# A change to a kernel

A Trainium2 kernel in raw Bass. Each change is traced through the code before it is run; then its result is given, and at the end why.

## The inputs

From the reference program:

~~~python
kernel_name = 'mk_flamingo_gated_d2_seqx_r4_74d05b'
~~~

The reference program's inputs, by name, type and shape:

~~~text
x: float32 [8, 256, 256]
ctx_512: float32 [8, 120, 128]
g_xattn: float32 [2]
g_ffn: float32 [2]
L0_xattn_Wq: float32 [256, 256]
L0_xattn_bq: float32 [256]
L0_xattn_Wk: float32 [128, 256]
L0_xattn_bk: float32 [256]
L0_xattn_Wv: float32 [128, 256]
L0_xattn_bv: float32 [256]
L0_ffn_gate_w: float32 [12, 256]
L0_ffn_expert_bias: float32 [12]
L0_ffn_w1: float32 [8, 512, 256]
L0_ffn_w2: float32 [8, 256, 512]
L1_xattn_Wq: float32 [256, 256]
L1_xattn_bq: float32 [256]
L1_xattn_Wk: float32 [128, 256]
L1_xattn_bk: float32 [256]
L1_xattn_Wv: float32 [128, 256]
L1_xattn_bv: float32 [256]
L1_xattn_Wo: float32 [256, 256]
L1_xattn_bo: float32 [256]
L1_ffn_weight: float32 [256, 256]
L1_ffn_bias: float32 [256]
~~~

## The kernel

This version passes the check below. Parts that the changes do not touch are left out, as marked.

~~~python
import itertools
from contextlib import ExitStack
import concourse.bass as bass
import numpy as np
from concourse import mybir
ALU = mybir.AluOpType
ACT = mybir.ActivationFunctionType
AX = mybir.AxisListType.X
F32, F32R, BF16, F16, I32 = (mybir.dt.float32, mybir.dt.float32r, mybir.dt.bfloat16, mybir.dt.float16,
                             mybir.dt.int32)
P = 128
B, S, D = 8, 256, 256
LK = 120
U = S // P
TILES = B * U
XP = D + 2
KP = LK + 12
VP = D + 12
C = D // P
E_ALL, E_FFN, FF = 12, 8, 512
# ... lines 21 to 26 left out
BLOCKS = 2 * TILES + E_FFN - 1
PAIRS = (BLOCKS + 1) // 2
Y_ROWS, ZEROS = 1 + 2 * TILES * P + 2 * P, 4 * CHUNK
HEADS, DK = 16, 16
NB = 4
# ... lines 32 to 57 left out
def build(nc, x, ctxT, wq0T, wk0, wv0, bq0, bk0, bv0, gateT, gbias, wmoe, wq1, wk1, wv1, wo1,
          bq1, bk1, bv1, bo1, wfT, bf, gains, c_ident, c_tri, c_count, c_token, c_head, out):
    ctx = ExitStack()
    with ctx:
        HB = B // 2 * LK
        def sb(name, shape, dt=F32, stack=ctx):
            return stack.enter_context(nc.sbuf_tensor(name, shape, dt))
        def sem(name):
            return ctx.enter_context(nc.semaphore(name))
        two = [ctx.enter_context(nc.psum_tensor(f"two{i}", [P, 1024], F32)) for i in range(4)]
        bank = [two[i // 2][:, i % 2 * 512:i % 2 * 512 + 512] for i in range(8)]
# ... lines 69 to 113 left out
        wq1_sb = sb("wq1_sb", [P, C, D])
        bo1_sb = sb("bo1_sb", [2, D])
# ... lines 116 to 127 left out
        before = sb("before", [P, E_FFN + 1, E_FFN + 1], F32, con)
# ... lines 129 to 135 left out
        lim2 = sb("lim2", [P, BLOCKS + 4], F32, con)
# ... lines 137 to 159 left out
        prob = sb("prob", [P, 2, U * LK], F32, att)
# ... lines 161 to 170 left out
        first = sb("first", [P, 2, E_FFN + 1], F32, rt)
# ... lines 172 to 182 left out
        onecol = sb("onecol", [P, TILES, BLOCKS, 2], F16, rt)
        tokcol = sb("tokcol", [P, TILES, BLOCKS, 2], F16, rt)
        cmp = sb("cmp", [P, BLOCKS + 4, 2 * E_FFN], F32, rt)
        blk = sb("blk", [P, BLOCKS + 4], F32, rt)
        blks = sb("blks", [P, 2, PAIRS], F32, rt)
        spare = sb("spare", [P, 2], F32, rt)
        second = sb("second", [P, BLOCKS], F32, rt)
        unused = sb("unused", [P, BLOCKS], F32, rt)
# ... lines 191 to 197 left out
        th = sb("th", [P, FF], F32, ex_)
        gate = sb("gate", [P, 2, FF], F32, ex_)
        gh = sb("gh", [P, 2, FF], F32R, ex_)
        gl = sb("gl", [P, 2, FF], F32R, ex_)
# ... lines 202 to 206 left out
        kpart = sb("kpart", [P, 2, C * LK])
        pad0 = sb("pad0", [P, 2 * XP - 2 * C * LK])
# ... lines 209 to 215 stand in the diff
        ql = sb("ql", [P, 2, C, S], F32R)
        xT2 = sb("xT2", [P, C, S])
# ... lines 218 to 226 left out
        xn_sb = sb("xn_sb", [P, TILES * D])
        one2 = sb("one2", [2, P], F32R)
# ... lines 229 to 237 stand in the diff
        mean3 = sb("mean3", [P, 2, U, 2])
        var3 = sb("var3", [P, 2, U])
# ... lines 240 to 246 stand in the diff
        rsum2 = sb("rsum2", [P, C, HEADS])
        att_o = sb("att_o", [P, C, U, P])
        oT = sb("oT", [P, C, S])
        amx = sb("amx", [P, B + 2])
# ... lines 251 to 260 left out
        sxn = sb("sxn", [P, P], F32R)
        zf = sb("zf", [P, 2, 2 * D], BF16)
# ... lines 263 to 270 stand in the diff
        (merge_pe, merge_act, merge_dve, kq_done, kq_ok, v0_done, v0_ok) = sems(
            "merge_pe merge_act merge_dve kq_done kq_ok v0_done v0_ok")
# ... lines 273 to 275 left out
        (xT_done, xT_copied, spread_ok, scores_done, max_done, exp_done, probT_done, probT_copied, pv_done, x1_done,
         gsum_done, gate_ok0, wvT_done, wvT_kept, wvg_done, vg_ok, var0_ok, rstd0_ok, var1_ok, rstd1_ok) = sems(
# ... lines 278 to 280 left out
        split_h, split_l = sems("split_h split_l")
        (pairs_ok, rank_done, dif_ok, ex_ok, onerow_ok, onerow_used, slots_done, slots_kept, blocks_kept, goals_kept, iota_ok, zeroed) = sems(
            "pairs_ok rank_done dif_ok ex_ok onerow_ok onerow_used slots_done slots_kept blocks_kept goals_kept iota_ok "
            "zeroed")
        (xq_ok, xgT_done, xh_ok, xl_ok, h_done, th_ok, gate_ok, g_done, gh_ok, gl_ok, y_done, y_kept) = sems(
            "xq_ok xgT_done xh_ok xl_ok h_done th_ok gate_ok g_done gh_ok gl_ok y_done y_kept")
        (x2_ok, st2_ok, var2_ok, rstd2_ok, xn2_ok, xt_done, xt_ok, q_done, q_ok, ql_ok, kp_ok, know_ok, v_ok,
         sel_ok, s_done, max_ok, nmx_ok, nt_done, nmT_ok, st_done, e_ok, pv_done2, vT_ok, w_done, o_ok, ot_done, oT_ok,
         bo_ok, bv_done, wo_done, x3_ok, var3_ok, rstd3_ok, xn3_ok, amax_ok, vT_last, xc3_last, rowmax_ok,
         y_first) = sems(
            "x2_ok st2_ok var2_ok rstd2_ok xn2_ok xt_done xt_ok q_done q_ok ql_ok kp_ok know_ok v_ok sel_ok "
            "s_done max_ok nmx_ok nt_done nmT_ok st_done e_ok pv_done2 vT_ok w_done o_ok ot_done oT_ok bo_ok bv_done wo_done "
            "x3_ok var3_ok rstd3_ok xn3_ok amax_ok vT_last xc3_last rowmax_ok "
            "y_first")
        (red_ok, red_done, scale_ok, scale2_ok, one2_ok, sxn_ok, wf8_ok, ym_ok, yf_ok, yt_ok, y8_done, y8T_ok, acc_done,
         zf_ok, of_ok) = sems(
# ... lines 297 to 331 left out
        X_LOADS = ((0, 1), (1, 4), (4, 6), (6, 8))
        def x_load(b):
            return next(k for k, (lo, hi) in enumerate(X_LOADS) if lo <= b < hi)
        def x_here(eng, b):
            lo, hi = X_LOADS[x_load(b)]
            eng.wait_ge(x_in[x_load(b)], 16 * (hi - lo))
# ... lines 338 to 372 left out
        def _(sp):
            xv = x.rearrange("(b p u) n -> p b u n", p=P, u=U)
            x4 = x_sb[:].rearrange("p (b u n) -> p b u n", b=B, u=U)[:, :, :, 0:D]
            sp.dma_start(ctxT_sb[:], ctxT).then_inc(ctx_in, 16)
            sp.dma_start(x4[:, 0], xv[:, 0]).then_inc(x_in[0], 16)
            sp.dma_start(gate_sb[:, :, 0:E_ALL], gateT).then_inc(gate_in, 16)
            sp.dma_start(gbias_sb[:], gbias.partition_broadcast(P)).then_inc(gate_in, 16)
            sp.wait_ge(wq_in, 32)
# ... lines 381 to 383 left out
            for m in range(LOADS):
# ... lines 385 to 392 left out
                if m == 0:
                    for b in range(4, B):
                        sp.dma_start(x4[:, b], xv[:, b]).then_inc(x_in[x_load(b)], 16)
                    for dst, src in late:
                        sp.dma_start(dst, src).then_inc(con_in, 16)
                    sp.dma_start(bv1_sb[:], bv1.rearrange("o (c p) -> p (o c)", p=P),
                                 allow_slow_non_contiguous=True).then_inc(con_in, 16)
            sp.dma_start(wf_sb[:], wfT).then_inc(wf_in, 16)
# ... lines 401 to 406 left out
            for dst, src in ((wq1_sb, wq1), (bq1_sb, bq1), (wo1_sb, wo1)):
                sp.dma_start(dst[:], src).then_inc(l1_in, 16)
            sp.dma_start(bo1_sb[:], bo1.partition_broadcast(2)).then_inc(l1_in, 16)
# ... lines 410 to 414 left out
            sp.wait_ge(y_done, BLOCKS)
            sp.dma_start(bf_sb[:], bf.partition_broadcast(3)).then_inc(wf_in, 16)
            for k in range(2):
                sp.wait_ge(y_stored[k], 16 * ((BLOCKS + 1 - k) // 2))
# ... lines 419 to 428 left out
        def _(pool):
            pool.dma_start(ident[:], c_ident).then_inc(id_in, 16)
            pool.dma_start(gains_sb[:], gains.partition_broadcast(P)).then_inc(cst_in, 16)
            pool.dma_start(tri[:], c_tri).then_inc(cst_in, 16)
            pool.dma_start(count[:], c_count).then_inc(cst_in, 16)
            pool.dma_start(token[:], c_token).then_inc(cst_in, 16)
            pool.dma_start(kmask[:], c_head).then_inc(cst_in, 16)
# ... lines 436 to 446 left out
            def root0(k):
                lo, hi = ROOTS0[k]
# ... lines 449 to 451 left out
                pool.tensor_tensor(std0[:, lo:hi, :], var0[:, lo:hi, :], rstd0[:, lo:hi, :], ALU.mult).then_inc(rstd0_ok, 1)
            def root1(k):
                lo, hi = ROOTS1[k]
# ... lines 455 to 460 left out
            def low(n):
                pool.wait_ge(split_h, n + 1)
                c = cols(n, CHUNK)
                pool.tensor_tensor(wl[:, c], wl[:, c].bitcast(F32), wh[:, c], ALU.subtract).then_inc(split_l, 1)
# ... lines 465 to 519 left out
            def split_keys(b):
# ... lines 521 to 523 left out
                pool.tensor_tensor(kpart[:, 1], kt1[:, cols(b, C * LK)], kpart[:, 0], ALU.subtract).then_inc(kp_ok, 1)
# ... lines 525 to 528 left out
            pool.wait_ge(goals_kept, 1)
            pool.wait_ge(zeroed, 16 * ZERO_LOADS)
            for n in range(BLOCKS):
# ... lines 532 to 540 stand in the diff
            pool.memset(vnow[:, :, :, DK + 1:2 * DK], 0.0)
            pool.memset(vnow[:, :, :, DK:DK + 1], 1.0)
            values_of(0)
# ... lines 544 to 551 left out
        def _(act):
            for dst, src in ((wk0_sb, wk0), (bk0_sb, bk0)):
                act.dma_start(dst[:], src).then_inc(wk_in, 16)
            for dst, src in ((wq0_sb, wq0T), (bq0_sb, bq0)):
                act.dma_start(dst[:], src).then_inc(wq_in, 16)
            act.dma_start(wv0_sb[:], wv0).then_inc(wv_in, 16)
            act.dma_start(bv0_sb[:], bv0.partition_broadcast(P)).then_inc(wv_in, 16)
# ... lines 559 to 561 left out
            def gains_of():
                act.wait_ge(cst_in, IN_CST)
# ... lines 564 to 579 left out
            def spread_std(b):
                if b == 0:
                    act.wait_ge(id_in, 16)
# ... lines 583 to 694 left out
            act.wait_ge(con_in, IN_CON)
# ... lines 696 to 716 left out
            def gh_of(i, k):
                wait(act, g_done, 2 * i + k + 1)
                wait(act, y_done, 2 * i + k - 1)
                nc.scalar.activation(gh[:, k, :], bank[4 + k][:], ACT.Copy).then_inc(gh_ok, 1)
            def keep_y(i, k):
                wait(act, y_done, 2 * i + k + 1)
                wait(act, y_stored[k], 16 * i)
                nc.scalar.activation(y_sb[:, k, :], bank[6 + k][:, 0:D], ACT.Copy).then_inc(y_kept, 1)
            def slot(i, k):
                if live(i, k, 4):
                    xh_of(*ahead_of(i, k, 4))
                if live(i, k, 5):
                    norm_of(*ahead_of(i, k, 5))
                if live(i, k, 3):
                    th_of(*ahead_of(i, k, 3))
                if live(i, k, 0):
                    keep_y(i, k)
                if live(i, k, 2):
                    gh_of(*ahead_of(i, k, 2))
            def pair(i):
                slot(i, 0)
                slot(i, 1)
# ... lines 739 to 755 left out
            def mask_keys(b):
                act.wait_ge(kp_ok, b + 1)
                wait(act, st_done, 2 * (b - 1))
                for k in range(2):
                    ins = nc.scalar.activation(know[:, b % 2, :, k, :], kpart[:].rearrange("p s (c k) -> p (s c) k", c=C),
                                               ACT.Copy, scale=kmask[:, k:k + 1])
                ins.then_inc(know_ok, 1)
            def copy_q(b):
                act.wait_ge(q_done, b + 1)
                wait(act, st_done, 2 * (b - 1))
                for m in range(C):
                    ins = nc.scalar.activation(qh[:, b % 2, m, :], query_bank(b)[:, m * S:(m + 1) * S], ACT.Identity,
                                               bias=bq1_sb[:, m:m + 1])
                ins.then_inc(q_ok, 1)
# ... lines 770 to 800 left out
            def scale_last():
                act.wait_ge(rstd3_ok, B)
                act.wait_ge(xc3_last, U)
                act.wait_ge(rowmax_ok, 1)
                for u in range(U):
# ... lines 806 to 829 stand in the diff
            copy_values(0, 0)
            norm2(2)
            for t in range(3, B + 2):
                if 0 <= t - 3:
                    copy_values(t - 3, 1)
                if t - 1 < B:
                    copy_xT2(t - 1)
                    mask_keys(t - 1)
# ... lines 838 to 845 left out
                if t - 1 < B:
                    copy_q(t - 1)
# ... lines 848 to 899 left out
            rescale(6)
            rescale(7)
# ... lines 902 to 907 stand in the diff
                for u in range(U):
                    ins = dve.bn_stats(stat_t[:, u, :], tile_of(b, u))
# ... lines 910 to 915 left out
            def stats0(b):
                x_here(dve, b)
                spreads(b, stat0, mean0)
                dve.tensor_reduce(var0[:, b, :], mean0[:, b, :, 1:3], AX, ALU.add).then_inc(var0_ok, 1)
            def sum_queries():
                dve.wait_ge(wq_in, 32)
# ... lines 922 to 929 left out
            def copy_biases():
                dve.wait_ge(merge_pe, BIASES)
                dve.tensor_copy(biases[:], bank[1][:, 0:C + 2]).then_inc(merge_dve, 1)
            def scale_values():
                dve.wait_ge(wv_in, 32)
# ... lines 935 to 937 left out
            def values_by_gate():
                dve.wait_ge(wvg_done, 1)
                own.mark(dve.tensor_scalar(bvg[:, D:VP], bank[4][:, E_ALL:2 * E_ALL], gain[:, 0:1], None, ALU.mult))
                dve.tensor_scalar(vg[:, D:VP], bank[4][:, 0:E_ALL], gain[:, 0:1], None, ALU.mult).then_inc(vg_ok, 1)
                own.settle()
# ... lines 943 to 945 left out
            def centre_gate():
                dve.wait_ge(gsum_done, 1)
                at = kq[:, :, 0:C * KP].rearrange("p b (c k) -> p b c k", k=KP)[:, :, :, LK:KP]
                total = bank[2][:, 0:E_ALL].unsqueeze(1).to_broadcast([P, B, E_ALL])
                for c in range(C):
                    own_gate = gate_sb[:, c, 0:E_ALL].unsqueeze(1).to_broadcast([P, B, E_ALL])
                    ins = dve.scalar_tensor_tensor(at[:, :, c, :], total, 2.0 / D, own_gate, ALU.mult, ALU.add)
                ins.then_inc(gate_ok0, 1)
            def max0_of(b):
                dve.wait_ge(scores_done, b + 1)
                wait(dve, exp_done, b - 1)
                at = bank[6 + b % 2][:, 0:U * KP].rearrange("p (u k) -> p u k", u=U)
# ... lines 958 to 964 left out
            def add_x1(b):
                dve.wait_ge(pv_done, b + 1)
                at = two[1][:].rearrange("p (u n) -> p u n", u=U)
# ... lines 968 to 972 left out
                for u in range(U):
                    ins = dve.scalar_tensor_tensor(tile_of(b, u), at[:, u, 0:D], rsum[:, u:u + 1], tile_of(b, u), ALU.mult,
# ... lines 975 to 982 left out
            def then(ins):
                own.mark(ins)
                own.settle()
            def wide(ap, n):
                return ap.unsqueeze(2).to_broadcast([P, ap.shape[1], n])
            def over(ap, n):
                return ap.unsqueeze(1).to_broadcast([P, n, ap.shape[1]])
            def logits_of(lo, hi):
                dve.wait_ge(gate_in, 32)
                dve.wait_ge(rstd1_ok, root_of(hi - 1, ROOTS1))
                t, n = slice(U * lo, U * hi), U * (hi - lo)
                then(dve.tensor_tensor(logits[:, t, :], logits[:, t, :], wide(x3[:, t, D], E_ALL), ALU.mult))
                then(dve.tensor_tensor(logits[:, t, :], logits[:, t, :], over(gbias_sb[:, 0:E_ALL], n), ALU.add))
            def highest(k, src):
                then(dve.tensor_reduce(top[:, k], src, AX, ALU.max))
            def mark_highest(k, src):
                then(dve.tensor_tensor(marked, src, wide(top[:, k], E_ALL), ALU.is_equal))
                then(dve.scalar_tensor_tensor(marked, marked, -64.0, over(count[:, 0:E_ALL], TILES), ALU.mult, ALU.add))
            def keep_first(k):
                then(dve.tensor_reduce(pick[:], marked, AX, ALU.min))
                then(dve.tensor_tensor(hot[:, k], marked, wide(pick[:], E_ALL), ALU.is_equal))
            def leave():
                then(dve.scalar_tensor_tensor(logits, hot[:, 0], -3.0e38, logits, ALU.mult, ALU.add))
            stats0(0)
# ... lines 1007 to 1018 stand in the diff
            dve.memset(before[:, E_FFN, E_FFN:E1], 1.0)
            dve.memset(part[:, 0, E_FFN:E1], -float(P))
            dve.memset(part[:, 1, E_FFN:E1], 0.0)
            dve.tensor_scalar(block0[:], count[:, 0:E_FFN], float(P), None, ALU.mult)
# ... lines 1023 to 1028 stand in the diff
            stats0(5)
            max0_of(1)
            stats0(6)
# ... lines 1032 to 1034 left out
            stats0(7)
# ... lines 1036 to 1072 left out
            dve.tensor_tensor(dif[:], top[:, 1, :], top[:, 0, :], ALU.subtract).then_inc(dif_ok, 1)
# ... lines 1074 to 1084 left out
            dve.tensor_tensor(place[:], ranks, over(block0[:], TILES), ALU.add)
            then(dve.tensor_tensor(ahead[:], part[:].unsqueeze(2).to_broadcast([P, 2, E1, E1]),
                                   before[:].unsqueeze(1).to_broadcast([P, 2, E1, E1]), ALU.mult))
            then(dve.tensor_reduce(first[:], ahead[:], AX, ALU.add))
            dve.tensor_tensor(move1[:], first[:, 0, 0:E_FFN], to_1[:], ALU.add)
            then(dve.scalar_tensor_tensor(move2[:], first[:, 1, 0:E_FFN], first[:, 0, E_FFN:E1], first[:, 0, 0:E_FFN], ALU.add,
                                          ALU.subtract))
            dve.scalar_tensor_tensor(over1[:], ranks, float(P), over(move1[:], TILES), ALU.is_ge, ALU.mult)
            then(dve.scalar_tensor_tensor(over2[:], ranks, 2.0 * P, over(move2[:], TILES), ALU.is_ge, ALU.mult))
# ... lines 1094 to 1100 left out
            then(dve.scalar_tensor_tensor(row[:].rearrange("p t k -> p (t k)"), up[:], -BLOCK_UP, pos[:], ALU.add,
                                          ALU.subtract))
# ... lines 1103 to 1105 left out
            then(dve.tensor_tensor(onecol[:], cols_are[:].unsqueeze(1).to_broadcast([P, TILES, BLOCKS, 2]),
                                   by_two(col[:], TILES, BLOCKS), ALU.is_equal))
            then(dve.tensor_tensor(tokcol[:], onecol[:], by_two(token16[:], TILES, BLOCKS), ALU.mult))
# ... lines 1109 to 1111 left out
                                  by_two(row[:, 4 * n:4 * n + 4], 4, P), ALU.is_equal).then_inc(onerow_ok, 1)
            dve.wait_ge(xn_stored, 16 * B)
            dve.tensor_scalar(spare[:], token[:, 0:2], 2.0 * TILES * P + 1.0, None, ALU.add)
# ... lines 1115 to 1125 stand in the diff
                ins = dve.scalar_tensor_tensor(blk_i[:] if k == 2 else blks[:, k, :], blk[:, n:n + BLOCKS:2],
                                               float(E_FFN ** (k + 1)), blks[:, k - 1, :] if k else blk[:, 0:BLOCKS:2],
                                               ALU.mult, ALU.add)
# ... lines 1129 to 1131 left out
            dve.tensor_scalar(second[:], bank[3][:, 0:BLOCKS], 0.0, float(TILES * P), ALU.is_lt, ALU.mult)
            for k in range(2):
                ins = dve.tensor_scalar(unused[:, k::2], bank[3][:, k:BLOCKS:2], 0.0, spare[:, k:k + 1], ALU.is_equal, ALU.mult)
# ... lines 1135 to 1139 left out
            def low(n):
                dve.wait_ge(split_h, n + 1)
                c = cols(n, CHUNK)
                own.mark(dve.tensor_tensor(wl[:, c], wl[:, c].bitcast(F32), wh[:, c], ALU.subtract))
            for n in range(POOL_LOWS, CHUNKS):
                low(n)
            def weights(part):
# ... lines 1147 to 1152 left out
                elif part == 1:
                    then(dve.tensor_scalar(cw[:], wval[:].rearrange("p k t -> p (k t)"), gain[:, 1:2], 0.5, ALU.mult, ALU.mult))
                    then(dve.tensor_tensor(wgt[:], wgt[:], wval[:], ALU.subtract))
# ... lines 1156 to 1167 left out
            def xl_of(i, k):
                wait(dve, xh_ok, 2 * i + k + 1)
                dve.tensor_tensor(xl[:, k, :], bank[k][:, 0:D], xh[:, k, :], ALU.subtract).then_inc(xl_ok, 1)
# ... lines 1171 to 1174 left out
            def gl_of(i, k):
                wait(dve, gh_ok, 2 * i + k + 1)
                dve.tensor_tensor(gl[:, k, :], bank[4 + k][:], gh[:, k, :], ALU.subtract).then_inc(gl_ok, 1)
            def slot(i, k):
                if live(i, k, 4):
                    xl_of(*ahead_of(i, k, 4))
                if live(i, k, 3):
                    gate_of(*ahead_of(i, k, 3))
                if live(i, k, 2):
                    gl_of(*ahead_of(i, k, 2))
            def pair(i):
                slot(i, 0)
                slot(i, 1)
            def quantise_wf(n):
# ... lines 1189 to 1194 left out
                dve.scalar_tensor_tensor(wf8[:], wfe[:].bitcast(F32), LEAST, wf_sb[:], ALU.max,
                                         ALU.subtract).then_inc(wf8_ok, 1)
            def pair_xz(i):
                for k in range(2):
                    slot(i, k)
# ... lines 1200 to 1203 left out
            dve.wait_ge(wf_in, 16)
            dve.tensor_reduce(red[:, 1:2], wf_sb[:], AX, ALU.max, apply_absolute_value=True).then_inc(red_ok, 1)
            gate_of(0, 0)
            slot(-1, 0)
            dve.wait_ge(red_done, 1)
            own.mark(dve.tensor_reduce(red[:, 3:4], bank[7][:, 0:P], AX, ALU.max))
            slot(-1, 1)
            for n, (i, k) in enumerate(((0, 0), (0, 1), (1, 0), (1, 1), (2, 0), (2, 1))):
                slot(i, k)
                if n < 3:
                    weights(n)
                elif n == 3:
                    scale_of_wf()
                else:
# ... lines 1218 to 1224 stand in the diff
                if b == 0:
                    dve.wait_ge(y_first, 16)
# ... lines 1227 to 1248 left out
            def low_q(b):
                dve.wait_ge(q_ok, b + 1)
                for m in range(C):
                    ins = dve.scalar_tensor_tensor(ql[:, b % 2, m, :], query_bank(b)[:, m * S:(m + 1) * S], bq1_sb[:, m:m + 1],
                                                   qh[:, b % 2, m, :], ALU.add, ALU.subtract)
                ins.then_inc(ql_ok, 1)
            def maxima(b, u, p):
                dve.wait_ge(s_done, 2 * b + u + 1)
                src = ring(ring_of_scores(b, u) + p)[:].rearrange("p (j n) -> p j n", j=2)[:, :, 0:HG * LK]
                dve.tensor_reduce(nm[:, u, 2 * HG * p:2 * HG * (p + 1)].rearrange("p (j h) -> p j h", j=2),
                                  src.rearrange("p j (h k) -> p j h k", k=LK), AX, ALU.max, negate=True).then_inc(max_ok, 1)
            def split_max(b):
                dve.wait_ge(max_ok, 4 * b + 4)
                wait(dve, nt_done, b)
                at = nmx[:].rearrange("p u (j i) -> p (u j) i", i=2 * DK)
                src = nm[:].rearrange("p u (j i) -> p (u j) i", i=HG)
                then(dve.tensor_copy(at[:, :, 0:2 * HG:2].bitcast(F32R), src))
                dve.tensor_tensor(at[:, :, 1:2 * HG:2], src, at[:, :, 0:2 * HG:2], ALU.subtract).then_inc(nmx_ok, 1)
            def divide(b, r):
                dve.wait_ge(w_done, 2 * b + r + 1)
                wait(dve, ot_done, 2 * (b - 1) + r + 1)
                at = turned(b, r).rearrange("p (h d) -> p h d", d=2 * DK)
                then(dve.reciprocal(rsum2[:, r, :], at[:, :, DK]))
                dve.tensor_tensor(att_o[:, r].rearrange("p u (h d) -> p (u h) d", d=DK), at[:, :, 0:DK],
                                  wide(rsum2[:, r, :], DK), ALU.mult).then_inc(o_ok, 1)
# ... lines 1274 to 1296 left out
            def largest_of(b):
                dve.wait_ge(xn3_ok, b + 1)
                dve.tensor_reduce(amx[:, b:b + 1], xn_sb[:, cols(b, U * D)], AX, ALU.max,
                                  apply_absolute_value=True).then_inc(amax_ok, 1)
# ... lines 1301 to 1304 left out
            def largest_of_last():
# ... lines 1306 to 1312 left out
                dve.tensor_tensor(amx[:, B - 1:B + 1], rowmax[:], rstd3[:, (B - 1) % 2, :], ALU.mult).then_inc(amax_ok, 1)
            def split_bf():
                dve.wait_ge(wf_in, 32)
# ... lines 1316 to 1341 stand in the diff
            split_max(0)
            for u in range(U):
                combine(1, u)
                stats2(1, u)
            spread2(1)
            dve.tensor_scalar(sxn[:], ident[:], 0.0, None, ALU.mult)
            dve.tensor_scalar(bfn[:].rearrange("p (k n) -> p k n", k=U), over(ident[:], U), 0.0, None, ALU.mult)
            dve.wait_ge(bv_done, 1)
            then(dve.scalar_tensor_tensor(bon[:], bank[1][0:2, 0:D], -1.0, bo1_sb[:], ALU.mult, ALU.subtract))
            then(dve.tensor_copy(boh[:], bon[:]))
            dve.scalar_tensor_tensor(bo2[:], boh[:].bitcast(F32), ident[0:2, 1:2], bon[:], ALU.mult,
                                     ALU.subtract).then_inc(bo_ok, 1)
            for t in range(2, B + 1):
                if t < B:
                    combine(t, 0)
# ... lines 1357 to 1369 left out
                maxima(t - 1, 0, 0)
                maxima(t - 1, 0, 1)
                divide(t - 2, 0)
                maxima(t - 1, 1, 0)
                divide(t - 2, 1)
                maxima(t - 1, 1, 1)
# ... lines 1376 to 1389 left out
            dve.wait_ge(amax_ok, B + 1)
            dve.tensor_reduce(red[:, 0:1], amx[:], AX, ALU.max, apply_absolute_value=True).then_inc(red_ok, 1)
# ... lines 1392 to 1412 left out
            dve.scalar_tensor_tensor(sxn[0:3, :], sxh[:].bitcast(F32), ident[0:3, 2:3], sxp[:], ALU.mult,
                                     ALU.subtract).then_inc(sxn_ok, 1)
# ... lines 1415 to 1440 left out
        def _(pe):
            def transpose_wk():
                pe.wait_ge(id_in, 16)
                pe.wait_ge(wk_in, 32)
# ... lines 1445 to 1447 left out
            def transpose_x0(b):
                if b == 0:
                    pe.wait_ge(id_in, 16)
                x_here(pe, b)
                wait(pe, xT_copied, b)
                for c in range(C):
                    for u in range(U):
                        k = (2 * b + u) * XP + c * P
# ... lines 1456 to 1461 stand in the diff
                              skip_group_check=True)
            def merge():
# ... lines 1464 to 1481 left out
            def keys_by_query(n):
# ... lines 1483 to 1486 left out
                elif n >= 4:
# ... lines 1488 to 1491 left out
                pe.matmul(keys_bank(n), w, ctxT_sb[:, h * HB:(h + 1) * HB], start=True, stop=True,
                          skip_group_check=True).then_inc(kq_done, 1)
            def gate_sums():
                pe.wait_ge(gate_in, 32)
# ... lines 1496 to 1500 left out
            def transpose_wv():
                pe.wait_ge(wv_in, 32)
# ... lines 1503 to 1506 left out
            def values_gate():
                pe.wait_ge(gate_ok0, 1)
                pe.wait_ge(wvT_kept, 1)
                for k in range(2):
                    for c in range(C):
                        ins = pe.matmul(bank[4][:, k * E_ALL:(k + 1) * E_ALL], wvT[:, k, c, :],
                                        kq[:, 0, c * KP + LK:(c + 1) * KP], start=c == 0, stop=c == C - 1,
                                        skip_group_check=True)
                ins.then_inc(wvg_done, 1)
            def values0(b):
# ... lines 1517 to 1524 left out
                pe.matmul(dst, ctxT_sb[:, cols(b, LK)], vg[:], start=True, stop=True,
                          skip_group_check=True).then_inc(v0_done, 1)
            def scores0(b):
# ... lines 1528 to 1532 left out
                for u in range(U):
                    dst = bank[6 + b % 2][:, u * KP:(u + 1) * KP]
                    for c in range(C):
                        pe.matmul(dst, xT[:, b, c, u, :], kq[:, b, cols(c, KP)], start=c == 0, stop=False,
                                  skip_group_check=True)
                    ins = pe.matmul(dst[:, 0:LK], spread0[:, b % 2, u, :], kq[:, b, C * KP:C * KP + LK], start=False,
                                    stop=True, skip_group_check=True)
                ins.then_inc(scores_done, 1)
            def transpose_prob(b):
                pe.wait_ge(exp_done, b + 1)
                wait(pe, probT_copied, b)
                for u in range(U):
                    ins = pe.transpose(bank[0][0:LK, u * P:(u + 1) * P], prob[:, b % 2, u * LK:(u + 1) * LK], ident[:])
# ... lines 1546 to 1556 left out
            def products1(lo, hi):
                for n, (what, m, h) in list(enumerate(P1))[lo:hi]:
                    wait(pe, p1_act, n - 3)
                    if n == 0:
                        pe.wait_ge(con_in, IN_CON)
                        pe.wait_ge(exp_done, B)
                    elif n == 1:
                        pe.wait_ge(v0_ok, B)
                    elif n == 3:
                        pe.wait_ge(probT_copied, B)
                    if what == "kt1":
                        ins = pe.matmul(p1_bank(n)[:, 0:HB], wk1_sb[:, m * P:(m + 1) * P], ctxT_sb[:, h * HB:(h + 1) * HB],
                                        start=True, stop=True)
                    else:
                        ins = pe.matmul(p1_bank(n)[0:LK, 0:D], ctxT_sb[:, m * LK:(m + 1) * LK], wv1_sb[:], start=True,
                                        stop=True)
                    ins.then_inc(p1_mm, 1)
# ... lines 1574 to 1580 stand in the diff
            merge()
            merge_biases()
            keys_by_query(0)
# ... lines 1584 to 1655 left out
            def experts(i):
                e = pe.value_load(blk_i[0:1, cols(i, 1)], min_val=0, max_val=E_FFN ** 4 - 1)
                return [e // E_FFN ** k % E_FFN * WE for k in range(4)]
# ... lines 1659 to 1666 left out
            def y_part(k, e, n):
# ... lines 1668 to 1672 left out
                if n == 3 * FC - 1:
                    ins.then_inc(y_done, 1)
# ... lines 1675 to 1699 left out
            def mix(i, k, e_y, e_h):
                y, h, x, g = live(i, k, 0), live(i, k, 3), live(i, k, 4), live(i, k, 2)
                (hi, hk), (xi, xk), (gi, gk) = ahead_of(i, k, 3), ahead_of(i, k, 4), ahead_of(i, k, 2)
                if x:
                    wait_x(xi, xk)
                    for c in range(C):
                        x_part(xk, c)
                if h:
                    wait_h(hi, hk)
                for n in range(3 * C):
                    if h:
                        h_part(hk, e_h, n)
                    if y:
                        if n == 0:
                            wait_y(i, k)
                        y_part(k, e_y, 2 * n)
                        y_part(k, e_y, 2 * n + 1)
                if g:
                    wait_g(gi, gk)
                    for c in range(FC):
                        g_part(gk, c)
            def pair(i):
                e = experts(i)
                for k in range(2):
                    mix(i, k, e[k], e[2 + k])
            mix(-2, 0, None, None)
            mix(-2, 1, None, e0[0])
            mix(-1, 0, None, e0[1])
            whole(1, 1, 7)
            mix(-1, 1, None, e1[0])
            for i in range(3):
                pair(i)
            def transpose_x(b):
                pe.wait_ge(xn2_ok, b + 1)
                wait(pe, vT_ok, 2 * (b - 1))
                for c in range(C):
                    for u in range(U):
# ... lines 1737 to 1745 stand in the diff
                wait(pe, oT_ok, min(b, B - 2))
                for u in range(U):
                    ins = pe.transpose(bank[0][:, u * P:(u + 1) * P], nmx[:, u, :], ident[:])
                ins.then_inc(nt_done, 1)
            def queries(b, m):
                pe.wait_ge(xt_ok, b + 1)
                wait(pe, o_ok, 2 * (b - 1))
                for c in range(C):
                    ins = pe.matmul(query_bank(b)[:, m * S:(m + 1) * S], wq1_sb[:, c, m * P:(m + 1) * P], xT2[:, c, :],
                                    start=(c == 0), stop=(c == C - 1))
                if m == C - 1:
                    ins.then_inc(q_done, 1)
            def scores(b, u):
# ... lines 1759 to 1763 left out
                for c in range(C):
                    for i, (q, part) in enumerate(((qh, 0), (qh, 1), (ql, 0))):
                        for j in range(NB):
                            g = slice(32 * j, 32 * j + 32)
                            at = j % 2 * 512 + c * 2 * LK
                            ins = pe.matmul(ring(n + j // 2)[:, at:at + 2 * LK], q[g, b % 2, c, u * P:(u + 1) * P],
                                            know[g, b % 2, part * C + c].rearrange("p k n -> p (k n)"),
                                            start=(i == 0), stop=(i == 2), skip_group_check=True)
                ins.then_inc(s_done, 1)
            def products_by_key(b, r, k, i, tiles):
                for j in range(2 * tiles.start, 2 * tiles.stop):
                    g = slice(32 * j, 32 * j + 32)
                    at = j % 2 * 512 + k * S
                    w, a = ((know[g, b % 2, r, k, :], qh[g, b % 2, r, :]),
                            (know[g, b % 2, C + r, k, :], qh[g, b % 2, r, :]),
                            (know[g, b % 2, r, k, :], ql[g, b % 2, r, :]),
                            (sel[g, 2 * r + k, :], nmT[g, :]))[i]
# ... lines 1781 to 1824 left out
            def transpose_o(b, r):
# ... lines 1826 to 1828 left out
                elif b == B - 1:
# ... lines 1830 to 1833 left out
            def start_projection(b):
                pe.matmul(projected(b), one2[:], bo2[:].unsqueeze(1).to_broadcast([2, U, D]), start=True, stop=False,
                          skip_group_check=True)
            def project_half(b, u, c, last):
                ins = pe.matmul(projected(b)[:, u * D:(u + 1) * D], oT[:, c, u * P:(u + 1) * P], wo1_sb[:, c, :],
                                start=False, stop=last, skip_group_check=True)
# ... lines 1840 to 1846 left out
                    start_projection(b)
                for c in range(C):
                    project_half(b, u, c, u == U - 1 and c == C - 1)
# ... lines 1850 to 1861 stand in the diff
            scores(0, 0)
            for c in range(C):
# ... lines 1864 to 1879 stand in the diff
            queries(1, 1)
            values(0, 0, 0)
            scores(1, 0)
            values(0, 0, 1)
            for t in range(2, B):
# ... lines 1885 to 1896 left out
                queries(t, 0)
                transpose_max(t - 1)
                queries(t, 1)
# ... lines 1900 to 1940 left out
            for r in range(C):
                pe.wait_ge(oT_ok, B + r)
                for u in range(U):
                    ins = pe.matmul(last_rows(u), oT[:, r, u * P:(u + 1) * P], wo1_sb[:, r, :], start=False, stop=r == C - 1,
                                    skip_group_check=True)
# ... lines 1946 to 2033 left out
~~~

## The check

Each version is built for the chip and then run in the instruction-level simulator with its race detector on. The run must end, and the outputs must be finite and agree with the reference within bounds. A version can fail by a data race, a semaphore race, a deadlock, NaN or inf, wrong values, a read of memory that it has not written, or a refusal by the build. The simulator fills memory that was never written with NaN and refuses most reads of bytes that still belong to an earlier tile. The race detector takes semaphore waits and drains, with what follows from them, as order. Queue order serves between TensorE's matmuls and transposes, except in the row-tile case below; on another engine it does not order a compute instruction's write after an earlier compute instruction's read, whatever the distance. It also counts as data races, when nothing orders them, two engines on one PSUM bank and 32-partition quadrant, reads included; two matmuls from different row tiles of one tiling mode into one bank and quadrant; and two Pool instructions in which different Q7 cores both read or both write the same 16 partitions, the cores being counted from each operand's start partition. A wait on an engine's compute instruction covers its earlier compute instructions. Most reads of SBUF or PSUM bytes last written under another tensor's name are refused, padding included.

## Change 1, to the kernel above

~~~diff
--- before.py
+++ after.py
@@ -209,7 +209,13 @@
         know = sb("know", [P, 2, 2 * C, 2, LK], F32R)
         pad1 = sb("pad1", [P, 6 * D + FF - 8 * C * LK])
         qh = sb("qh", [P, 2, C, S], F32R)
-        pad2 = sb("pad2", [P, 4 * FF + 2 * D])
+        pad2 = sb("pad2", [P, FF])
+        sel = sb("sel", [P, NB, LK], F32R)
+        pad3 = sb("pad3", [P, 2 * FF - NB * LK])
+        nmx = sb("nmx", [P, U, P])
+        own_col = sb("own_col", [P, NB, NB])
+        own_head = sb("own_head", [P, NB])
+        pad4 = sb("pad4", [P, FF - U * P - NB * NB - NB + 2 * D])
         yg0 = sb("yg0", [P, 2, U, D], F32, y0s)
         y0s.close()
         xq2 = sb("xq2", [P, 2, U, D])
@@ -229,9 +235,6 @@
         bon = sb("bon", [2, D])
         boh = sb("boh", [2, D], F32R)
         bo2 = sb("bo2", [2, D], F32R)
-        own_col = sb("own_col", [P, NB, NB])
-        own_head = sb("own_head", [P, NB])
-        sel = sb("sel", [P, NB, LK], F32R)
         vnow = sb("vnow", [LK, 3, HEADS, 2 * DK])
         yg = sb("yg", [P, 2, 2, U, D])
         stat3 = sb("stat3", [P, U, 6])
@@ -240,7 +243,6 @@
         less3 = sb("less3", [P, 2, U])
         rstd3 = sb("rstd3", [P, 2, U])
         nm = sb("nm", [P, U, HEADS])
-        nmx = sb("nmx", [P, U, P])
         nmT = sb("nmT", [P, S], F32R)
         pT = sb("pT", [LK, C, 2, 4 * S])
         vT = sb("vT", [P, C, 2 * S])
@@ -263,8 +265,8 @@
         of = sb("of", [P, 4, 2 * D])
         def sems(names):
             return [sem(name) for name in names.split()]
-        (ctx_in, gate_in, con_in, wk_in, wq_in, wv_in, id_in, cst_in, wf_in, l1_in) = sems(
-            "ctx_in gate_in con_in wk_in wq_in wv_in id_in cst_in wf_in l1_in")
+        (ctx_in, gate_in, con_in, wk_in, wq_in, wv_in, id_in, cst_in, wf_in, l1_in, warm_ok) = sems(
+            "ctx_in gate_in con_in wk_in wq_in wv_in id_in cst_in wf_in l1_in warm_ok")
         (set_up, gain_ok, act_tick, dve_tick, pool_tick, dve_own, pool_own) = sems(
             "set_up gain_ok act_tick dve_tick pool_tick dve_own pool_own")
         p1_mm, p1_act = sems("p1_mm p1_act")
@@ -532,9 +534,9 @@
                 if n + AHEAD < BLOCKS:
                     gather(n + AHEAD)
                 scatter(n)
-                if n == BLOCKS - 7:
+                if n == BLOCKS - 11:
                     root2(0)
-                elif n == BLOCKS - 3:
+                elif n == BLOCKS - 5:
                     pool.wait_ge(xq_ok, BLOCKS)
                     split_keys(0)
             pool.wait_ge(y_done, BLOCKS)
@@ -806,24 +808,28 @@
                     t = cols(2 * (B - 1) + u, D)
                     ins = nc.scalar.activation(xn_sb[:, t], xn_sb[:, t], ACT.Copy, scale=rstd3[:, (B - 1) % 2, u:u + 1])
                 ins.then_inc(xn3_ok, 1)
-            with act.Fori(1, PAIRS - 3) as i:
+            with act.Fori(1, PAIRS - 5) as i:
                 pair(i)
+            slot(PAIRS - 5, 0)
             norm2(0)
-            pair(PAIRS - 3)
+            slot(PAIRS - 5, 1)
+            pair(PAIRS - 4)
+            slot(PAIRS - 3, 0)
             copy_xT2(0)
+            slot(PAIRS - 3, 1)
             slot(PAIRS - 2, 0)
             act.wait_ge(l1_in, 16 * 4)
+            copy_q(0)
             mask_keys(0)
             slot(PAIRS - 2, 1)
-            copy_q(0)
             pair(PAIRS - 1)
+            mask_keys(1)
             nc.scalar.activation(one2[:], ones[0:2, :], ACT.Copy).then_inc(one2_ok, 1)
             copy_max(0)
             exp_of(0, 0, 0)
             exp_of(0, 0, 1)
             exp_of(0, 1, 0)
             norm2(1)
-            mask_keys(1)
             exp_of(0, 1, 1)
             copy_xT2(1)
             copy_q(1)
@@ -902,6 +908,7 @@
         @block.vector
         def _(dve):
             own = Chain(dve, dve_own, dve_tick)
+            dve.memset(prob[:], 1.0).then_inc(warm_ok, 1)
             def tile_of(b, u):
                 return x_tile(2 * b + u)
             def spreads(b, stat_t, mean_t):
@@ -1007,12 +1014,6 @@
             sum_queries()
             centre_queries()
             scale_values()
-            copy_biases()
-            centre_gate()
-            stats0(1)
-            stats0(2)
-            stats0(3)
-            values_by_gate()
             dve.wait_ge(cst_in, IN_CST)
             E1 = E_FFN + 1
             then(dve.tensor_tensor(before[:], over(count[:, 0:E1], E1), wide(count[:, 0:E1], E1), ALU.is_lt))
@@ -1023,6 +1024,12 @@
             dve.tensor_scalar(to_1[:], count[:, 0:E_FFN], -float(P), float(P * (E_FFN - 1)), ALU.mult, ALU.add)
             for k, lim in enumerate((lim1, lim2)):
                 dve.tensor_scalar(lim[:], count[:, 0:BLOCKS + 4], -float(E_FFN + k), float(P), ALU.add, ALU.mult)
+            copy_biases()
+            centre_gate()
+            stats0(1)
+            stats0(2)
+            stats0(3)
+            values_by_gate()
             max0_of(0)
             stats0(4)
             copy_v0(0)
@@ -1115,11 +1122,11 @@
             n, E2 = BLOCKS + 4, 2 * E_FFN - 1
             dve.scalar_tensor_tensor(cmp[:, :, 0:E_FFN - 1], over(first[:, 0, 1:E_FFN], n), 0.0, wide(lim1[:], E_FFN - 1),
                                      ALU.add, ALU.is_le)
-            then(dve.scalar_tensor_tensor(cmp[:, :, E_FFN - 1:E2], over(first[:, 1, 0:E_FFN], n), first[:, 0, E_FFN:E1],
-                                          wide(lim2[:], E_FFN), ALU.add, ALU.is_le))
             dve.wait_ge(slots_done, 1)
             dve.tensor_reduce(slot_i[:], bank[3][:, 0:BLOCKS].unsqueeze(2), AX, ALU.max,
                               apply_absolute_value=True).then_inc(slots_kept, 1)
+            then(dve.scalar_tensor_tensor(cmp[:, :, E_FFN - 1:E2], over(first[:, 1, 0:E_FFN], n), first[:, 0, E_FFN:E1],
+                                          wide(lim2[:], E_FFN), ALU.add, ALU.is_le))
             then(dve.tensor_reduce(blk[:], cmp[:], AX, ALU.add))
             then(dve.scalar_tensor_tensor(blk[:], cmp[:, :, E_FFN - 1], -float(E_FFN), blk[:], ALU.mult, ALU.add))
             for k, n in enumerate((1, 3, 4)):
@@ -1218,7 +1225,7 @@
                     quantise_wf(n - 4)
             with dve.Fori(3, B + 3) as i:
                 pair_xz(i)
-            with dve.Fori(B + 3, PAIRS - 6) as i:
+            with dve.Fori(B + 3, PAIRS - 8) as i:
                 pair(i)
             def combine(b, u):
                 t = x_tile(2 * b + u)
@@ -1316,26 +1323,27 @@
                 then(dve.tensor_scalar(bfp[:], bf_sb[:], red[0:3, 7:8], None, ALU.mult))
                 then(dve.tensor_copy(bfh[:], bfp[:]))
                 dve.scalar_tensor_tensor(bfn[0:3, :], bfh[:].bitcast(F32), ident[0:3, 1:2], bfp[:], ALU.mult, ALU.subtract)
-            pair(PAIRS - 6)
             for u in range(U):
-                slot(PAIRS - 5, u)
+                slot(PAIRS - 8, u)
                 combine(0, u)
-            slot(PAIRS - 4, 0)
+            slot(PAIRS - 7, 0)
             stats2(0, 0)
             stats2(0, 1)
-            slot(PAIRS - 4, 1)
+            slot(PAIRS - 7, 1)
             spread2(0)
-            for i in range(PAIRS - 3, PAIRS):
+            with dve.Fori(PAIRS - 6, PAIRS - 2) as i:
                 pair(i)
+            slot(PAIRS - 2, 0)
+            dve.wait_ge(l1_in, 16 * 4)
             low_q(0)
-            dve.wait_ge(l1_in, 16 * 4)
-            dve.wait_ge(y_done, BLOCKS)
+            dve.wait_ge(y_done, BLOCKS - 1)
             dve.memset(nmx[:], 0.0)
-            dve.memset(amx[:, B + 1:B + 2], 1e-12).then_inc(amax_ok, 1)
             heads = ident[:].rearrange("p (j i k) -> p j i k", j=NB, k=2)[:, :, 0:NB, :]
             then(dve.tensor_reduce(own_col[:], heads, AX, ALU.add))
             then(dve.tensor_reduce(own_head[:], own_col[:].rearrange("p j i -> p i j"), AX, ALU.add))
             dve.tensor_copy(sel[:], wide(own_head[:], LK)).then_inc(sel_ok, 1)
+            dve.wait_ge(y_done, BLOCKS)
+            dve.memset(amx[:, B + 1:B + 2], 1e-12).then_inc(amax_ok, 1)
             for u in range(U):
                 for p in range(2):
                     maxima(0, u, p)
@@ -1456,6 +1464,12 @@
                         ins = pe.transpose(bank[5][:, c * S + u * P:c * S + u * P + P], x_sb[:, k:k + P], ident[:])
                 ins.then_inc(xT_done, 1)
             def warm(n):
+                if n == 0:
+                    pe.wait_ge(warm_ok, 1)
+                    for _ in range(4):
+                        pe.matmul(bank[7][:, 0:HB], prob[:, 0, 0:P], prob[:].rearrange("p b n -> p (b n)")[:, 0:HB], start=True,
+                                  stop=True, skip_group_check=True)
+                    return
                 pe.wait_ge(ctx_in, 16)
                 for _ in range(n):
                     pe.matmul(bank[7][:, 0:HB], ctxT_sb[:, 0:P], ctxT_sb[:, 0:HB], start=True, stop=True,
@@ -1574,7 +1588,8 @@
             def busy(dst, n):
                 for _ in range(n):
                     pe.matmul(dst, wh[:, 0:P], wh[:, 0:CHUNK], start=True, stop=True, skip_group_check=True)
-            warm(1)
+            warm(0)
+            warm(2)
             transpose_x0(0)
             transpose_wk()
             warm(1)
@@ -1737,9 +1752,9 @@
                         ins = pe.transpose(rows_bank(b)[:, c * S + u * P:c * S + u * P + P],
                                            xq2[:, b % 2, u, c * P:(c + 1) * P], ident[:])
                 ins.then_inc(xt_done, 1)
-            def unread(n, width, at=2):
+            def unread(n, width, at=2, lo=0):
                 for _ in range(n):
-                    pe.matmul(bank[at][:, 0:width], wq1_sb[:, 0, 0:P], wq1_sb[:].rearrange("p c n -> p (c n)")[:, 0:width],
+                    pe.matmul(bank[at][:, lo:lo + width], wq1_sb[:, 0, 0:P], wq1_sb[:].rearrange("p c n -> p (c n)")[:, 0:width],
                               start=True, stop=True)
             def transpose_max(b):
                 pe.wait_ge(nmx_ok, b + 1)
@@ -1850,12 +1865,14 @@
             with pe.Fori(3, PAIRS - 3) as i:
                 pair(i)
             pe.wait_ge(l1_in, 16 * 4)
-            pair(PAIRS - 3)
+            e = experts(PAIRS - 3)
+            mix(PAIRS - 3, 0, e[0], e[2])
             transpose_x(0)
+            mix(PAIRS - 3, 1, e[1], e[3])
+            queries(0, 0)
+            queries(0, 1)
             e = experts(PAIRS - 2)
             mix(PAIRS - 2, 0, e[0], None)
-            queries(0, 0)
-            queries(0, 1)
             mix(PAIRS - 2, 1, e[1], None)
             e = experts(PAIRS - 1)
             mix(PAIRS - 1, 0, e[0], None)
@@ -1864,16 +1881,22 @@
                 ins = pe.matmul(bank[1][0:2, 0:D], bv1_sb[:, c:c + 1].to_broadcast([P, 2]), wo1_sb[:, c, :], start=c == 0,
                                 stop=c == C - 1)
             ins.then_inc(bv_done, 1)
+            unread(1, C * D, 0)
             pe.wait_ge(y_kept, BLOCKS)
             scores(0, 1)
-            unread(2, C * D, 0)
+            unread(3, C * D, 0)
             pe.wait_ge(sel_ok, 1)
             scores_by_key(0, 0)
+            unread(2, D, 1, D)
             transpose_max(0)
+            unread(2, D, 1, D)
             less_maxima(0, 0)
+            unread(4, D, 1, D)
             scores_by_key(0, 1)
             less_maxima(0, 1)
+            unread(6, D, 1, D)
             transpose_x(1)
+            unread(2, D, 1, D)
             pe.wait_ge(bo_ok, 1)
             pe.wait_ge(one2_ok, 1)
             queries(1, 0)
~~~

### Trace

1. Hunks in order.
- Layout: `pad2` is cut into `pad2`, `sel`, `pad3`, `nmx`, `own_col`, `own_head`, `pad4`; the old declarations go.
- New semaphore `warm_ok`.
- Pool: `root2(0)` at n = BLOCKS-11, `split_keys(0)` at BLOCKS-5.
- ACT: `norm2(0)`, `copy_xT2(0)`, `copy_q(0)`, `mask_keys(1)` move earlier.
- DVE: `prob` memset at the start; `copy_biases` to `values_by_gate` after the constants; `slot_i` reduce before the second `cmp` write.
- DVE tail: `combine(0)` and `stats2(0)` three pairs earlier, `nmx`/`sel` after y_done BLOCKS-1.
- PE: `warm(0)` reads `prob` into bank 7; `unread` takes `lo`; `transpose_x(0)` and `queries(0)` move up; new `unread` calls write bank 0 and bank 1 columns 256..511.

2. Layout sum. Old `pad2`: 4*512+512 = 2560 words. New: 512+480+(1024-480)+256+16+4+(512-256-16-4+512) = 2560. The old declarations further down go and free their space. The widths fit `gh` (1024), `gl` (1024) and a y buffer of 2D. Offset 512..991 is then `gh[:, 1]`, and 1536..1811 is `gl[:, 1]`.

3. Does `nmx` or `sel` overwrite live expert data? BLOCKS = 2*16+8-1 = 39, PAIRS = 20. DVE waits `y_done` >= 38, so blocks 0..37 are finished. Block 38 has k = 0 and uses `gh[:, 0]`, `gl[:, 0]`. Both new tensors sit on k = 1 halves, whose last user is block 37. This closes, on the offsets inferred from the pads.

4. Does `copy_q(0)` overwrite `gate` too early? `qh[:, 0]` has 512 words and by the pads lies on `gate[:, 0]`, last used by block 38. `queries(0)` now precedes `mix(18, 0)`, so `q_done` no longer covers the last transpose of `gate`. But ACT first runs `slot(PAIRS - 2, 0)`: `live(18, 0, 2)` is block 38, so `gh_of` waits `g_done` >= 39. That covers the last `gate` read. Closed.

5. `prob` for the warm-up: the flat width is 2*240 = 480 = HB, and the memset covers it all before `warm_ok` reaches 1. The later ACT write of `prob` follows `scores_done`, which comes after the warm matmuls on PE. Whether bytes of `prob` serve an earlier tensor is not printed. Bank 7 was already the warm bank.

6. Could the tail hang? ACT `slot(17, 0)` needs y34, g36 and x38, all in PE's `mix(17, 0)`; `copy_xT2(0)` then needs `transpose_x(0)`, placed directly after that mix. PE `queries(0)` needs `xt_ok`, which ACT gives before `slot(17, 1)`. Pool's `root2(0)` at n = 28 needs DVE `spread2(0)`, after `slot(PAIRS - 7, 1)`: position 27, with gl 29, gate 30, xl 31. Nothing printed closes a circle. The source of `y_first` is left out.

7. DVE reorderings. `slots_done` is waited between the two `cmp` writes; the second write still precedes the `blk` reduce with `then`, and the first write is earlier in the chain. The `before` block reads `count` after `cst_in`; `copy_biases` keeps its `merge_pe` wait. Fine. `mask_keys(1)` waits `kp_ok` >= 2 and writes `know[:, 1]`, while batch 0 reads `know[:, 0]`. Fine.

8. New bank 0 work: `unread(1, C * D, 0)` is after `scores(0, 0)`. The bank 0 transposes of `transpose_max` follow on PE. The waits inside `scores` are left out.

9. New bank 1 work. `unread(2, D, 1, D)` expands to `pe.matmul(bank[at][:, lo:lo + width], ...)` with at = 1, columns 256..511, all 128 partitions: quadrants 0 to 3 of bank 1. Who else uses bank 1 then? DVE: `dve.wait_ge(bv_done, 1)`, then `scalar_tensor_tensor(bon[:], bank[1][0:2, 0:D], ...)`. That reads quadrant 0 of bank 1. The columns are disjoint, but the Trainium skill's PSUM page says two engines collide on one bank and quadrant even at disjoint columns.

10. Is that read ordered with the new writes? `bv_done` is incremented before every bank 1 `unread`, so it only keeps DVE after the bv matmuls. For the other direction PE must wait on something after `bon`: that is `bo_ok`, incremented after `boh` and `bo2`. `pe.wait_ge(bo_ok, 1)` stands after the last `unread(2, D, 1, D)`.

11. Do intermediate waits help? `transpose_max(0)` waits `nmx_ok` >= 1, given by `split_max(0)`, which DVE runs before `bon`. `less_maxima` takes ACT's copy of that maximum. `transpose_x(1)` waits `xn2_ok` >= 2, fed by `spread2(1)`, also before `bon`. On DVE's side, the printed waits between `split_max(0)` and `bon` do not name a PE event after the unreads; `combine(1, u)` and `stats2` work on gathered y and x. So 2+2+4+6+2 matmuls into bank 1 can run from before `nmx_ok` through past `spread2(1)`, and DVE's read falls beside them unordered. In the version before, the printed code had no PE write to bank 1 between `bv_done` and `bo_ok`, other than any in unseen helpers.

12. Value effect: `start=True` clears only has_written bits of the bank, and the bv group is complete, so columns 0..255 keep their data in an ordered simulator. The failure is therefore the bank conflict and not a wrong number.

13. Weighing: the layout, gate overlay and hang questions close on printed lines or show nothing. The bank 1 conflict between PE's `unread(..., 1, D)` and DVE's read for `bon` has no order in either direction, and the detector judges by order, so it should be reported on every schedule. The forecast is a data race on PSUM bank 1.

Verdict before the run: it fails with a data race (chance of passing: 7 in 100).

### Result

The version deadlocked.

~~~text
DeadlockException: Deadlock detected!
simulate(): machine quiescent with 6 timeline(s) still parked — deadlock:
  The program has branches, so an instruction said to be still to come may never run.
  Core 0: DVE is stuck at I-2236 (TensorTensor, kernel.py:1177): xh_ok (Sem164) is 39 and must be >= 40. Everything found on this core that adds to it has run; ACT I-1137 (Activation, kernel.py:714) is the last in program order.
  Core 0: SP is stuck at I-110 (DMACopy, kernel.py:418): y_done (Sem172) is 37 and must be >= 39. PE I-4443 (Matmult, kernel.py:1685) would add 1, but comes 25 instructions after I-4387, where PE is stuck; 1 more instruction would add to it.
  Core 0: PE is stuck at I-4387 (EventSemaphore, just before kernel.py:1712): gate_ok (Sem168) is 38 and must be >= 39. DVE I-2228 (TensorScalarPtr, kernel.py:1181) adds 1 on each pass of its loop, and DVE is stuck in that loop at I-2236; 1 more instruction would add to it.
  Core 0: PL is stuck at I-583 (RegisterMove, just before kernel.py:500): y_kept (Sem173) is 37 and must be >= 38. ACT I-1173 (Activation, kernel.py:726) would add 1, but comes 8 instructions after I-1162, where ACT is stuck; 1 more instruction would add to it.
  Core 0: ACT is stuck at I-1162 (EventSemaphore, just before kernel.py:722): g_done (Sem169) is 38 and must be >= 39. PE I-4391 (Matmult, kernel.py:1712) would add 1, but comes 4 instructions after I-4387, where PE is stuck.
~~~

## Trying a fix

DVE waits at `xh_ok` for 40 and it stays at 39, the count of all BLOCKS. `xl_of` waits for `2 * i + k + 1` with its block four ahead: `slot(17, 1)` asks for block 39, while the last is 38. Change 1 put pair 17 into `dve.Fori(PAIRS - 6, PAIRS - 2)`; a loop body, likely emitted once, cannot drop that part, as the former static `pair` did. `gate_of` for block 38 stands behind it, so `gate_ok` stays 38, PE stops, and ACT, Pool and SP wait on PE. Pair 17 must be static. The ACT and PE loops end before their parts run out. Steps 9 to 11 also hold: `unread` into bank 1 is unordered with the read for `bon`, so `bo_ok` must be waited before the first.

~~~diff
--- before.py
+++ after.py
@@ -1332,6 +1332,7 @@
             slot(PAIRS - 7, 1)
             spread2(0)
-            with dve.Fori(PAIRS - 6, PAIRS - 2) as i:
+            with dve.Fori(PAIRS - 6, PAIRS - 3) as i:
                 pair(i)
+            pair(PAIRS - 3)
             slot(PAIRS - 2, 0)
             dve.wait_ge(l1_in, 16 * 4)
@@ -1888,4 +1889,5 @@
             pe.wait_ge(sel_ok, 1)
             scores_by_key(0, 0)
+            pe.wait_ge(bo_ok, 1)
             unread(2, D, 1, D)
             transpose_max(0)
~~~

The loop now ends with pair 16, whose furthest block is 37; static pair 17 takes block 38 and omits 39. The earlier `bo_ok` wait orders every bank 1 filler after the read for `bon`. Its risk is a circle if left-out waits of `combine(1, u)`, `stats2` or `spread2(1)` need later PE work, which seems unlikely. The larger risk is an overlay or bank fault in left-out lines that the deadlock hid. Chance of passing: 66 in 100.

The patched version passed the check.

The run confirms the pair: the deadlock is gone and no race is reported; it was not run on a chip. The loop edit cures the deadlock. The moved `bo_ok` wait was not tested alone, so the bank 1 race is not proven by a run. It orders more than the fillers need: `transpose_max(0)` and `less_maxima(0, 0)` now also wait for `bon` to `bo2`, giving up their overlap with `combine(1, u)`. The later `bo_ok` wait is redundant.

## Why change 1 failed

The deciding rule comes from the code and the message: a DVE loop body is emitted once for all its passes, so Python's `if live(i, k, 4)` cannot switch a part off on the last one. What protected these lines before was `for i in range(PAIRS - 3, PAIRS)`, unrolled in Python with numbers that `live` could test. A chip would hang too: the Trainium skill's page on debugging hangs names unsatisfiable semaphore waits as a cause.

The trace in hindsight. Step 6 failed. It followed DVE only around `slot(PAIRS - 7, 1)` and closed with "Nothing printed closes a circle". The last trip of the new `dve.Fori(PAIRS - 6, PAIRS - 2)` was never traced, and no circle was needed: one wait for a nonexistent block suffices. Step 3's own 39 and 20 were enough to find it.

Step 13 repeats that error when it says that the hang questions "close on printed lines or show nothing". Its "on every schedule" is false: the hang comes before the `bon` read. Step 12's conclusion that the failure is the bank conflict, and step 13's forecast of a data race, are false for the same reason.

The bank 1 conflict of steps 9 to 11 was never reached by the failing version. The printed order supports it: no printed wait orders the `unread` calls against the `bon` read. The patched version waits for `bo_ok` before the first of them, so its pass does not show whether the detector would have reported the conflict.

To carry over. When unrolled tail pairs of a software pipeline are folded into a `Fori`, compute the furthest-ahead block of the last trip and its wait value against the number of blocks, because Python guards on the loop index cannot switch off inside one emitted body.
